# A change to a kernel

A Trainium2 kernel in Tile for eight cores. Each change is traced through the code before it is run; then its result is given, and at the end why.

## The inputs

From the reference program:

~~~python
kernel_name = 'mk_xattn_seq_d1_seqx_r4_2646a0'
~~~

The reference program's inputs, by name, type and shape, before any split over the cores:

~~~text
x: bfloat16 [2, 1024, 256]
ctx_1024: bfloat16 [2, 77, 256]
L0_xattn_sa_wq: bfloat16 [256, 256]
L0_xattn_sa_bq: bfloat16 [256]
L0_xattn_sa_wk: bfloat16 [256, 256]
L0_xattn_sa_bk: bfloat16 [256]
L0_xattn_sa_wv: bfloat16 [256, 256]
L0_xattn_sa_bv: bfloat16 [256]
L0_xattn_sa_wo: bfloat16 [256, 256]
L0_xattn_sa_bo: bfloat16 [256]
L0_xattn_ca_wq: bfloat16 [256, 256]
L0_xattn_ca_bq: bfloat16 [256]
L0_xattn_ca_wk: bfloat16 [256, 256]
L0_xattn_ca_bk: bfloat16 [256]
L0_xattn_ca_wv: bfloat16 [256, 256]
L0_xattn_ca_bv: bfloat16 [256]
L0_xattn_ca_wo: bfloat16 [256, 256]
L0_xattn_ca_bo: bfloat16 [256]
L0_xattn_ln1_g: bfloat16 [256]
L0_xattn_ln1_b: bfloat16 [256]
L0_xattn_ln2_g: bfloat16 [256]
L0_xattn_ln2_b: bfloat16 [256]
L0_xattn_ln3_g: bfloat16 [256]
L0_xattn_ln3_b: bfloat16 [256]
L0_xattn_router_w: bfloat16 [256, 8]
L0_xattn_router_b: bfloat16 [8]
L0_xattn_e_w1: bfloat16 [8, 256, 1024]
L0_xattn_e_b1: bfloat16 [8, 1024]
L0_xattn_e_w2: bfloat16 [8, 1024, 256]
L0_xattn_e_b2: bfloat16 [8, 256]
~~~

## The kernel

This version passes the check below.

~~~python
import numpy as np
import ml_dtypes
import concourse.bass as bass
import concourse.tile as tile
from concourse import mybir
BF = mybir.dt.bfloat16
F32 = mybir.dt.float32
U32 = mybir.dt.uint32
AF = mybir.ActivationFunctionType
ALU = mybir.AluOpType
D, H, HD, FF, E = 256, 16, 16, 1024, 8
SK = 77
CAP = 64
NEG = -1.0e30
def input_shard_spec():
    return {
        "x": ("core_a", None, None),
        "ctx_1024": ("core_a", None, None),
    }
def _tables():
    p = np.arange(128)
    cols = {}
    cols["i32"] = (p[:, None] == np.arange(32)[None, :]).astype(np.float32)
    cols["tri"] = (p[:, None] < p[None, :]).astype(np.float32) + 128.0 * np.eye(128)
    cols["iota"] = np.tile(128 + np.arange(CAP)[None, :], (128, 1))
    ind = np.zeros((128, 8, CAP))
    for f in range(8):
        ind[f, f, :] = 1.0
    cols["ind"] = ind.reshape(128, 8 * CAP)
    cols["mask8"] = np.where(p[:, None] // 16 == np.arange(8)[None, :], 0.25, 0.0)
    off, parts, o = {}, [], 0
    for k, v in cols.items():
        off[k] = (o, o + v.shape[1])
        o += v.shape[1]
        parts.append(v)
    tab = np.concatenate(parts, axis=1).astype(ml_dtypes.bfloat16)
    k = np.arange(128)
    msk = np.stack(
        [
            np.where((p[:, None] < 32) & (k[None, :] > 4 * p[:, None] + r), NEG, 0.0)
            for r in range(4)
        ]
    ).astype(ml_dtypes.bfloat16)
    return tab, off, msk, np.eye(128).astype(ml_dtypes.bfloat16)
def kernel(tc, ins, outs):
    nc = tc.nc
    I = {k.replace("L0_xattn_", ""): v[tuple(slice(None) for _ in v.shape)] for k, v in ins.items()}
    out = outs[0][:, :, :]
    tab_np, off, msk_np, id_np = _tables()
    tab_d = nc.inline_tensor(tab_np, name="ctab")
    msk_d = nc.inline_tensor(msk_np, name="cmask")
    id_d = nc.inline_tensor(id_np, name="cident")
    ET = mybir.EngineType
    psS_cm = tc.psum_pool(name="psS", bufs=4)
    with (
        tc.sbuf_pool(name="sb", bufs=1) as sb,
        tc.psum_pool(name="psC", bufs=1) as psC,
        tc.manual_schedule(engines={ET.Pool, ET.SP}),
    ):
        psS = psS_cm.__enter__()
        st, F, W, R = {}, {}, {}, {}
        def S(shape, dt=BF, name=None, bufs=None):
            return sb.tile(shape, dt, name=name, tag=name, bufs=bufs)
        def pbig(dt=F32, shape=(128, 512)):
            return psS.tile(list(shape), dt, name="big", tag="big")
        def pcb(dt=F32, shape=(128, 512)):
            return psC.tile(list(shape), dt, name="cb", tag="cb", bufs=2)
        def psm(shape, dt=F32, t=0):
            if t == 0:
                return psC.tile(shape, dt, name="sm", tag="sm")
            return st["psE"].tile(shape, dt, name="smb", tag="smb")
        x = I["x"][0]
        x_sb = S([128, 8, D], name="x_sb")
        xv = x.rearrange("(j p) d -> p j d", p=128)
        identt = S([128, 128], name="ident")
        ident = identt[:]
        nc.sync.dma_start(out=x_sb[:, 0:4, :], in_=xv[:, 0:4, :])
        nc.scalar.dma_start(out=identt[:], in_=id_d[:, :])
        def loadw(eng, name):
            t = S([128, 2, D], name=name)
            eng.dma_start(out=t[:], in_=I[name].rearrange("(k p) n -> p k n", p=128))
            W[name] = t
        cols = S([128, 16], name="cols")
        CN = ["sa_bq", "sa_bk", "ca_bq", "ca_bk", "ln1_g", "ln1_b", "ln2_g", "ln2_b"]
        def loadcol(eng, name):
            i = CN.index(name)
            with nc.allow_non_contiguous_dma(reason="small bias columns"):
                eng.dma_start(out=cols[:, 2 * i : 2 * i + 2], in_=I[name].rearrange("(k p) -> p k", p=128))
        def loadrow(eng, name, n=D):
            t = S([128, n], name=name + "_r")
            eng.dma_start(out=t[:], in_=I[name].unsqueeze(0).broadcast_to([128, n]))
            R[name] = t
        loadw(nc.scalar, "sa_wq")
        loadw(nc.sync, "sa_wk")
        loadcol(nc.gpsimd, "sa_bq")
        loadcol(nc.gpsimd, "sa_bk")
        tab = S([128, tab_np.shape[1]], name="tab")
        def T(k):
            return tab[:, off[k][0] : off[k][1]]
        zer = S([128, 512], name="zer")
        nc.vector.memset(zer[:], 0.0)
        dum = S([128, 1], F32, name="dum")
        nc.scalar.activation(dum[:], zer[:, 0:1], AF.Exp)
        nc.sync.dma_start(out=tab[:], in_=tab_d[:, :])
        r_act = nc.scalar.partition_id() % 4
        r_pe = nc.tensor.partition_id() % 4
        mskt = S([128, 128], name="mskt")
        nc.scalar.dma_start(out=mskt[:], in_=msk_d[bass.ds(r_act, 1)][0])
        nc.sync.dma_start(out=x_sb[:, 4:8, :], in_=xv[:, 4:8, :])
        loadw(nc.sync, "sa_wv")
        loadrow(nc.gpsimd, "sa_bv")
        xq = S([128, 2, D], name="xq")
        xqv = x.rearrange("(t p r) d -> r p t d", r=4, t=2)
        nc.scalar.dma_start(out=xq[:], in_=xqv[bass.ds(r_act, 1)][0])
        loadw(nc.sync, "sa_wo")
        ctx_sb = S([SK, D], name="ctx_sb")
        nc.sync.dma_start(out=ctx_sb[:], in_=I["ctx_1024"][0])
        for n in ["ca_wk", "ca_wv", "ca_wq", "ca_wo"]:
            loadw(nc.sync, n)
        V = S([128, 8, H, 17], name="V")
        V2 = S([SK, H, 17], name="V2")
        mhalf = S([128, 1], F32, name="mhalf")
        nc.gpsimd.memset(mhalf[:], -0.5)
        nc.gpsimd.memset(V[:, :, :, 16:17], 1.0)
        nc.gpsimd.memset(V2[:, :, 16:17], 1.0)
        loadrow(nc.gpsimd, "sa_bo")
        for n in ["ca_bk", "ca_bq", "ln1_g", "ln1_b", "ln2_g", "ln2_b"]:
            loadcol(nc.gpsimd, n)
        for n in ["ca_bv", "ln1_g", "ln1_b", "ca_bo", "ln2_g", "ln2_b", "ln3_g", "ln3_b"]:
            loadrow(nc.gpsimd, n)
        rw = S([128, 2, E], name="rw")
        nc.sync.dma_start(out=rw[:], in_=I["router_w"].rearrange("(k p) n -> p k n", p=128))
        loadrow(nc.sync, "router_b", E)
        b1t = S([128, E, 128], name="b1t")
        nc.vector.memset(b1t[:], 0.0)
        nc.sync.dma_start(out=b1t[0:8, :, :], in_=I["e_b1"].rearrange("e (f p) -> f e p", p=128))
        b1s = S([64, 128], name="b1s")
        nc.sync.dma_start(out=b1s[:], in_=I["e_b1"].rearrange("e (f p) -> (e f) p", p=128))
        w1, w2 = [], []
        for c in range(4):
            a = S([128, 2, 2, FF], name=f"w1_{c}")
            nc.sync.dma_start(out=a[:], in_=I["e_w1"][2 * c : 2 * c + 2].rearrange("e (k p) f -> p e k f", p=128))
            w1.append(a)
        b2t = S([128, 4, D], name="b2t")
        b2v = I["e_b2"].rearrange("(c h) d -> h c d", h=2)
        for hh in range(2):
            nc.sync.dma_start(out=b2t[64 * hh : 64 * hh + 64], in_=b2v[hh].unsqueeze(0).broadcast_to([64, 4, D]))
        for c in range(4):
            b = S([128, 2, 8, D], name=f"w2_{c}")
            nc.sync.dma_start(out=b[:], in_=I["e_w2"][2 * c : 2 * c + 2].rearrange("e (f p) d -> p e f d", p=128))
            w2.append(b)
        Pd = {}
        for d, nh in ((1, 4), (2, 8), (3, 16)):
            for h0 in range(0, H, nh):
                P = S([128, nh, 128], name=f"P{d}_{h0}")
                nc.vector.memset(P[:, :, 0 : 32 * d], 0.0)
                Pd[d, h0] = P
        colf = S([128, 16], F32, name="colf")
        mask8 = S([128, 8], F32, name="mask8")
        def C(name, k):
            i = 2 * CN.index(name) + k
            return colf[:, i : i + 1]
        wu = pbig()
        for i in range(6):
            nc.tensor.matmul(wu[:], zer[:, 0:128], zer[:], start=True, stop=True)
        xT = S([128, 2, 1024], name="xT")
        KT = S([128, 2, 1024], name="KT")
        QZ = S([128, 2, 2, 8, 128], name="QZ")
        Qs = S([128, 2, 2, 128], name="Qs")
        def x_transpose(hh):
            for k in range(2):
                ps = pcb(BF)
                for j in range(4):
                    nc.tensor.transpose(ps[:, j * 128 : (j + 1) * 128], x_sb[:, 4 * hh + j, k * 128 : (k + 1) * 128], ident)
                sl = slice(hh * 512, hh * 512 + 512)
                if k == 0:
                    nc.vector.tensor_copy(xT[:, k, sl], ps[:])
                else:
                    nc.scalar.copy(xT[:, k, sl], ps[:])
        def key_mm(hh, m):
            sl = slice(hh * 512, hh * 512 + 512)
            pk = pcb()
            for k in range(2):
                nc.tensor.matmul(pk[:], W["sa_wk"][:, k, m * 128 : (m + 1) * 128], xT[:, k, sl], start=(k == 0), stop=(k == 1))
            if hh == 0:
                nc.scalar.activation(KT[:, m, sl], pk[:], AF.Identity, bias=C("sa_bk", m))
            else:
                nc.vector.tensor_scalar(KT[:, m, sl], pk[:], C("sa_bk", m), None, ALU.add)
        def query_mm(t):
            ps = psm([128, 2, 128])
            for m in range(2):
                for k in range(2):
                    xTr = xT[:, k, t * 512 : (t + 1) * 512].rearrange("p (q r) -> p r q", r=4)[:, bass.ds(r_pe, 1), :]
                    nc.tensor.matmul(ps[:, m : m + 1, :], W["sa_wq"][:, k, m * 128 : (m + 1) * 128], xTr, start=(k == 0), stop=(k == 1))
            return ps
        def query_ev(t, m, ps):
            nc.vector.tensor_scalar(Qs[:, m, t, :], ps[:, m, :], C("sa_bq", m), None, ALU.add)
        def query_mask(t, m, eng):
            if eng is nc.gpsimd:
                for a in range(8):
                    eng.tensor_scalar(QZ[:, m, t, a, :], Qs[:, m, t, :], mask8[:, a : a + 1], 1.0, ALU.mult, ALU.mult)
            else:
                for h in range(2):
                    eng.tensor_tensor(QZ[:, m, t, 4 * h : 4 * h + 4], Qs[:, m, t, :].unsqueeze(1).broadcast_to([128, 4, 128]), T("mask8")[:, 4 * h : 4 * h + 4].unsqueeze(2).broadcast_to([128, 4, 128]), ALU.mult)
        def values(kb2):
            ps = pcb()
            for u in range(2):
                kb = kb2 * 2 + u
                for k in range(2):
                    nc.tensor.matmul(ps[:, 256 * u : 256 * u + 256], xT[:, k, kb * 128 : (kb + 1) * 128], W["sa_wv"][:, k, :], start=(k == 0), stop=(k == 1))
            bvb = R["sa_bv"][:].rearrange("p (h e) -> p h e", h=H)
            for u in range(2):
                nc.vector.tensor_tensor(V[:, kb2 * 2 + u, :, 0:16], ps[:, 256 * u : 256 * u + 256].rearrange("p (h e) -> p h e", h=H), bvb, ALU.add)
        def attn(t):
            nkb = 4 * t + 4
            offd = [(kb, 128, h0, 4) for h0 in range(0, H, 4) for kb in range(4 * t)]
            diag = [(4 * t, 128, h0, 4) for h0 in range(0, H, 4)]
            diag1 = [(4 * t + 1, 96, h0, 4) for h0 in range(0, H, 4)]
            if t == 0:
                units = diag[0:2] + diag1[0:2] + diag[2:4] + diag1[2:4]
            else:
                units = offd + diag + diag1
            units += [(4 * t + 2, 64, h0, 8) for h0 in (0, 8)] + [(4 * t + 3, 32, 0, 16)]
            def scores(u):
                kb, n, h0, nh = u
                dg = kb >= 4 * t
                Sp = pbig()
                i32 = T("i32").unsqueeze(1)
                o = Sp[:, 0 : nh * n].rearrange("p (a q) -> p a q", a=nh)
                for m in range(h0 // 8, (h0 + nh - 1) // 8 + 1):
                    a0 = max(h0, 8 * m)
                    a1 = min(h0 + nh, 8 * m + 8)
                    om = o[:, a0 - h0 : a1 - h0]
                    nc.tensor.matmul(om, KT[:, m, kb * 128 : (kb + 1) * 128], QZ[:, m, t, a0 - 8 * m : a1 - 8 * m, 128 - n :], start=True, stop=not dg)
                    if dg:
                        nc.tensor.matmul(om[:, :, 0:32], mskt[:], i32.broadcast_to([128, a1 - a0, 32]), start=False, stop=True)
                P = S([128, 4, 128], name="Pf", bufs=14) if n == 128 else Pd[(128 - n) // 32, h0]
                nc.scalar.activation(P[:, :, 128 - n :], o, AF.Exp)
                return P
            def pv(u, P):
                kb, n, h0, nh = u
                for a in range(nh):
                    nc.tensor.matmul(acc[:, h0 + a, :], P[:, a, :], V[:, kb, h0 + a, :], start=False, stop=(kb == nkb - 1), skip_group_check=True)
            def cost(u):
                return (u[1] * u[3] + 61) / 1200.0 + 0.01
            lag = 5 if t == 0 else 2
            N = len(units)
            Ps = [scores(u) for u in units[0:3]]
            yield 0.3
            done = 0
            i = 0
            while done < N:
                if i + 3 < N and i - done < 10:
                    Ps.append(scores(units[i + 3]))
                    if i + 4 == N:
                        st["sdone", t] = True
                    i += 1
                    adv = True
                elif i + 3 >= N and i < N:
                    i += 1
                    adv = True
                else:
                    adv = False
                if t == 0 or "accfree" in st:
                    if i >= lag and done == 0:
                        acc = psS.tile([128, H, 17], F32, name="acc", tag="acc", bufs=1)
                        st["acc", t] = acc
                        nc.tensor.matmul(acc[:], zer[:, 0:128], zer[:, 0:272].rearrange("p (h e) -> p h e", h=H), start=True, stop=False, skip_group_check=True)
                    for _ in range(2):
                        if i - done > lag or (i == N and done < N):
                            pv(units[done], Ps[done])
                            done += 1
                yield cost(units[i - 1]) if adv else 0.35
        def norm_proj(t, acc, wo, res, nm):
            rs = S([128, H], F32, name="rs" + nm)
            nc.vector.reciprocal(rs[:], acc[:, :, 16])
            on = S([128, H, HD], name="on" + nm)
            for k in range(2):
                hs = slice(8 * k, 8 * k + 8)
                nc.vector.tensor_tensor(on[:, hs, :], acc[:, hs, 0:16], rs[:, hs].unsqueeze(2).broadcast_to([128, 8, HD]), ALU.mult)
            if nm == "a0":
                st["accfree"] = True
            yield 0.9
            while "xr" not in st:
                yield 0.2
            ps = psm([128, 2, 128], BF, t=t)
            onf = on[:].rearrange("p h e -> p (h e)")
            for k in range(2):
                nc.tensor.transpose(ps[:, k, :], onf[:, k * 128 : (k + 1) * 128], ident)
            oT = S([128, 2, 128], name="oT" + nm)
            nc.vector.tensor_copy(oT[:], ps[:])
            yield 0.7
            pw = psm([128, D], t=t)
            nc.tensor.matmul(pw[:], ident, res, start=True, stop=False)
            for k in range(2):
                nc.tensor.matmul(pw[:], oT[:, k, :], wo[:, k, :], start=False, stop=(k == 1))
            st["pw"] = pw
        def ln_stats(y, nm):
            s6 = S([128, 6], F32, name="st" + nm)
            nc.vector.bn_stats(s6[:], y)
            mv = S([128, 2], F32, name="mv" + nm)
            nc.vector.bn_aggr(mv[:], s6[:])
            rstd = S([128, 1], F32, name="rstd" + nm)
            ve = S([128, 1], F32, name="ve" + nm)
            nc.vector.tensor_scalar(ve[:], mv[:, 1:2], 1e-5, None, ALU.add)
            nc.gpsimd.tensor_tensor(rstd[:], ve[:], mhalf[:], ALU.pow)
            return mv, rstd
        def ln_z(t, y, nm):
            mv, rstd = ln_stats(y[:], nm)
            z = S([128, D], name="z" + nm)
            for k in range(2):
                ks = slice(k * 128, k * 128 + 128)
                nc.vector.tensor_scalar(z[:, ks], y[:, ks], mv[:, 0:1], rstd[:], ALU.subtract, ALU.mult)
            yield 2.9
            ps = psm([128, 2, 128], BF, t=t)
            for k in range(2):
                nc.tensor.transpose(ps[:, k, :], z[:, k * 128 : (k + 1) * 128], ident)
            zT = S([128, 2, 128], name="zT" + nm)
            nc.vector.tensor_copy(zT[:], ps[:])
            st["z"] = (z, zT)
        def affine(z, g, b, nm):
            xg = S([128, D], F32, name="xg" + nm)
            nc.gpsimd.tensor_tensor(xg[:], z[:], R[g][:], ALU.mult)
            xn = S([128, D], name="xn" + nm)
            nc.gpsimd.tensor_tensor(xn[:], xg[:], b, ALU.add)
            return xn
        def cross(t, zT):
            nm = f"c{t}"
            q2 = S([128, 2, 128], name="q2" + nm)
            ps = psm([128, 2, 128], t=t)
            for m in range(2):
                for k in range(2):
                    nc.tensor.matmul(ps[:, m, :], F["wq"][:, k, m * 128 : (m + 1) * 128], zT[:, k, :], start=(k == 0), stop=(k == 1))
            for m in range(2):
                nc.vector.tensor_scalar(q2[:, m, :], ps[:, m, :], F["bq"][:, m : m + 1], None, ALU.add)
            yield 1.0
            P2 = S([SK, 16, 128], name=f"P2{t}")
            for g in range(4):
                Sp = pcb()
                for a in range(4):
                    nc.tensor.matmul(Sp[0:SK, a * 128 : (a + 1) * 128], K2[:, g // 2, 4 * (g % 2) + a, :], q2[:, g // 2, :], start=True, stop=True)
                st["lastexp"] = nc.scalar.activation(P2[:, 4 * g : 4 * g + 4, :].rearrange("p a q -> p (a q)"), Sp[0:SK], AF.Exp)
                yield 0.55 if g < 3 else 0.9
            acc = psm([128, H, 17], t=t)
            for m in range(2):
                for a in range(8):
                    nc.tensor.matmul(acc[:, m * 8 + a, :], P2[:, m * 8 + a, :], V2[:, m * 8 + a, :], start=True, stop=True)
            st["acc2"] = acc
        def route(t, z, zT, x2):
            nm = f"r{t}"
            ps = psm([128, E], t=t)
            for k in range(2):
                nc.tensor.matmul(ps[:], zT[:, k, :], F["rw"][:, k, :], start=(k == 0), stop=(k == 1))
            lg = S([128, E], F32, name="lg" + nm)
            nc.vector.tensor_tensor(lg[:], ps[:], F["rb"][:], ALU.add)
            mx = S([128, E], F32, name="mx" + nm)
            nc.vector.max(mx[:], lg[:])
            M = S([128, E], name="M" + nm)
            nc.vector.tensor_scalar(M[:], lg[:], mx[:, 1:2], None, ALU.is_ge)
            yield 0.9
            pp = psm([128, E], t=t)
            nc.tensor.matmul(pp[:], T("tri"), M[:], start=True, stop=True)
            Sel = S([128, E, CAP], name="Sel" + nm)
            for h in range(2):
                es = slice(4 * h, 4 * h + 4)
                nc.vector.tensor_tensor(Sel[:, es], T("iota").unsqueeze(1).broadcast_to([128, 4, CAP]), pp[:, es].unsqueeze(2).broadcast_to([128, 4, CAP]), ALU.is_equal)
            Xg = S([128, 2, E, CAP], name="Xg" + nm)
            st["Xg", t] = Xg
            yield 0.7
            pb = [pcb(), pcb()]
            for h in range(2):
                es = slice(4 * h, 4 * h + 4)
                cs = slice(256 * h, 256 * h + 256)
                for k in range(2):
                    nc.tensor.matmul(pb[k][:, cs], z[:, k * 128 : (k + 1) * 128], Sel[:, es].rearrange("p e s -> p (e s)"), start=True, stop=True)
                nc.vector.tensor_scalar(Xg[:, 0, es].rearrange("p e s -> p (e s)"), pb[0][:, cs], C("ln2_g", 0), C("ln2_b", 0), ALU.mult, ALU.add)
                nc.scalar.activation(Xg[:, 1, es].rearrange("p e s -> p (e s)"), pb[1][:, cs], AF.Identity, bias=C("ln2_b", 1), scale=C("ln2_g", 1))
            st["routed", t] = True
            yield 0.6
            dm = S([128, E], F32, name="dm" + nm)
            nc.vector.tensor_scalar(dm[:], mx[:], mx[:, 0:1], None, ALU.subtract)
            th = S([128, E], F32, name="th" + nm)
            nc.scalar.activation(th[:], dm[:], AF.Tanh, scale=0.5)
            yield 0.4
            num = S([128, E], F32, name="num" + nm)
            nc.vector.tensor_scalar(num[:], th[:], 1.0, None, ALU.add)
            den = S([128, E], F32, name="den" + nm)
            nc.vector.tensor_scalar(den[:], th[:], -1.0, 1.0, ALU.mult, ALU.add)
            rd = S([128, E], F32, name="rd" + nm)
            nc.vector.reciprocal(rd[:], den[:])
            ex = S([128, E], F32, name="ex" + nm)
            nc.vector.tensor_tensor(ex[:], num[:], rd[:], ALU.mult)
            yield 0.4
            sm = S([128, 1], F32, name="sm" + nm)
            nc.vector.reduce_sum(sm[:], ex[:], axis=mybir.AxisListType.X)
            rsm = S([128, 1], F32, name="rsm" + nm)
            nc.vector.reciprocal(rsm[:], sm[:])
            yield 0.3
            dd = S([128, 1], F32, name="dd" + nm)
            nc.vector.tensor_scalar(dd[:], ex[:, 1:2], ex[:, 0:1], rsm[:], ALU.subtract, ALU.mult)
            tt = S([128, 1], F32, name="tt" + nm)
            nc.scalar.activation(tt[:], dd[:], AF.Tanh, scale=-0.5)
            yield 0.5
            w2nd = S([128, 1], F32, name="wts" + nm)
            nc.vector.tensor_scalar(w2nd[:], tt[:], -0.5, 0.5, ALU.mult, ALU.add)
            f1 = S([128, E], F32, name="f1" + nm)
            nc.vector.tensor_scalar(f1[:], lg[:], mx[:, 0:1], tt[:], ALU.is_ge, ALU.mult)
            f2 = S([128, E], F32, name="f2" + nm)
            nc.vector.scalar_tensor_tensor(f2[:], M[:], w2nd[:], f1[:], ALU.mult, ALU.add)
            SW = S([128, E, CAP], name="SW" + nm)
            nc.gpsimd.tensor_tensor(SW[:], Sel[:], f2[:].unsqueeze(2).broadcast_to([128, E, CAP]), ALU.mult)
            yield 2.2
            pt = psm([128, 4, 128], BF, t=t)
            swf = SW[:].rearrange("p e s -> p (e s)")
            for c in range(4):
                nc.tensor.transpose(pt[:, c, :], swf[:, c * 128 : (c + 1) * 128], ident)
            SWT = S([128, 4, 128], name="SWT" + nm)
            nc.vector.tensor_copy(SWT[:], pt[:])
            st["SWT", t] = SWT
        def chain(t):
            yield from norm_proj(t, st["acc", t], W["sa_wo"], xr[:, t, :], f"a{t}")
            yield from ln_z(t, st["pw"], f"l1{t}")
            z1, z1T = st["z"]
            while "crossready" not in st:
                yield 0.2
            xr2 = affine(z1, "ln1_g", F["lb"][:], f"l1{t}")
            yield 0.4
            yield from cross(t, z1T)
            st["crossed", t] = True
            yield 0.5
            yield from norm_proj(t, st["acc2"], W["ca_wo"], xr2[:], f"b{t}")
            yield from ln_z(t, st["pw"], f"l2{t}")
            z2, z2T = st["z"]
            x2 = affine(z2, "ln2_g", R["ln2_b"][:], f"l2{t}")
            st["x2", t] = x2
            yield 0.4
            yield from route(t, z2, z2T, x2)
        def moe(t):
            nm = f"m{t}"
            hT = {}
            def up(e):
                c, u = divmod(e, 2)
                if u == 0:
                    hT[c] = S([128, 2, 8, CAP], name=f"hT_{c}")
                ph = psE.tile([128, 8, CAP], F32, name="ph", tag="ph", bufs=3)
                pe_bias = t == 0 or e < 3
                if pe_bias:
                    nc.tensor.matmul(ph[:].rearrange("p f s -> p (f s)"), b1t[:, e, :], T("ind"), start=True, stop=False, skip_group_check=True)
                for f in range(8):
                    for k in range(2):
                        nc.tensor.matmul(ph[:, f, :], w1[c][:, u, k, f * 128 : (f + 1) * 128], Xg[:, k, e, :], start=(k == 0 and not pe_bias), stop=(k == 1), skip_group_check=pe_bias)
                if pe_bias:
                    g = nc.scalar.activation(hT[c][:, u], ph[:], AF.Gelu)
                    if t == 0 and e == 0:
                        tc.add_manual_dep(g.ins, st["lastexp"].ins.name, mybir.DependencyInfo(mybir.DependencyClass.NoSync, mybir.DependencyReason.DATA), reason="one table switch")
                    return
                hb = S([128, 8, CAP], F32, name="hb", bufs=3)
                nc.vector.tensor_tensor(hb[:], ph[:], F["b1"][:, e * 8 : e * 8 + 8].unsqueeze(2).broadcast_to([128, 8, CAP]), ALU.add)
                nc.scalar.activation(hT[c][:, u], hb[:], AF.Gelu)
            def down(c):
                pe = psE.tile([128, D], F32, name="pe", tag="pe", bufs=1)
                for f in range(8):
                    for u in range(2):
                        nc.tensor.matmul(pe[64 * u : 64 * u + 64, :], hT[c][:, u, f, :], w2[c][:, u, f, :], start=(f == 0), stop=(f == 7), skip_group_check=True)
                eo = S([128, D], name=f"eo_{c}")
                nc.vector.tensor_tensor(eo[:], pe[:], b2t[:, c, :], ALU.add)
                return eo
            def scatter(c, eo):
                nc.tensor.matmul(st["py", t][:], st["SWT", t][:, c, :], eo[:], start=False, stop=(c == 3), skip_group_check=True)
            Xg = st["Xg", t]
            dt = 0.62
            for e in range(4):
                up(e)
                yield dt
            py = psm([128, D])
            st["py", t] = py
            nc.tensor.matmul(py[:], ident, st["x2", t][:], start=True, stop=False, skip_group_check=True)
            prev = None
            for c in range(4):
                eo = down(c)
                yield 1.2
                for e in (2 * c + 4, 2 * c + 5):
                    if e < 8:
                        up(e)
                        yield dt
                if prev is not None:
                    scatter(*prev)
                prev = (c, eo)
            yield 0.3
            scatter(*prev)
            mv, rstd = ln_stats(py[:], nm)
            t1 = S([128, D], F32, name="t1" + nm)
            nc.vector.scalar_tensor_tensor(t1[:], py[:], mv[:, 0:1], R["ln3_g"][:], ALU.subtract, ALU.mult)
            yo = S([128, D], name="yo" + nm)
            nc.vector.scalar_tensor_tensor(yo[:], t1[:], rstd[:], R["ln3_b"][:], ALU.mult, ALU.add)
            st["yo", t] = yo
        def gather(t):
            yo = st["yo", t]
            ev = S([128, 8, D], name=f"every{t}")
            with tc.collective(replica_groups=[list(range(8))], shared_outs=[ev[:]], sems=1) as cc:
                (recv,) = cc.sems
                cc.remote_dma_broadcast_einops(ev[:], yo[:], remote_sem=recv, repeat="R p f -> S p R f")
                cc.wait_inc(recv, 16, acquire=[ev[:]])
            ov = out.rearrange("b (t p r) d -> t p b (r d)", t=2, r=4)[t]
            nc.sync.dma_start(out=ov, in_=ev[:].rearrange("p (b r) d -> p b (r d)", b=2))
        xr = S([128, 2, D], name="xr")
        ctxT = S([128, 2, SK], name="ctxT")
        K2s = S([128, 2, SK], name="K2s")
        K2 = S([128, 2, 8, SK], name="K2")
        def second_half():
            pq = query_mm(1)
            query_ev(1, 0, pq)
            query_mask(1, 0, nc.vector)
            query_ev(1, 1, pq)
            query_mask(1, 1, nc.gpsimd)
            yield 1.6
            values(0)
            yield 0.8
            values(1)
            yield 1.0
            nc.vector.tensor_copy(colf[:, 4:16], cols[:, 4:16])
            F["wq"] = S([128, 2, D], name="wqf")
            F["rw"] = S([128, 2, E], name="rwf")
            F["bq"] = S([128, 2], F32, name="bqf")
            F["rb"] = S([128, E], F32, name="rbf")
            for k in range(2):
                nc.vector.tensor_scalar(F["wq"][:, k, :], W["ca_wq"][:, k, :], C("ln1_g", k), None, ALU.mult)
                nc.vector.tensor_scalar(F["rw"][:, k, :], rw[:, k, :], C("ln2_g", k), None, ALU.mult)
            for t in range(2):
                nc.gpsimd.tensor_tensor(xr[:, t, :], xq[:, t, :], R["sa_bo"][:], ALU.add)
            st["xr"] = True
            F["lb"] = S([128, D], F32, name="lb")
            ps = pcb(BF, (128, 2, 512))
            for k in range(2):
                nc.tensor.transpose(ps[:, k, 0:SK], ctx_sb[:, k * 128 : (k + 1) * 128], ident[0:SK, 0:SK])
            nc.vector.tensor_copy(ctxT[:], ps[:, :, 0:SK])
            yield 0.8
            ps = pcb()
            for m in range(2):
                for k in range(2):
                    nc.tensor.matmul(ps[:, m * 256 : m * 256 + SK], W["ca_wk"][:, k, m * 128 : (m + 1) * 128], ctxT[:, k, :], start=(k == 0), stop=(k == 1))
            for m in range(2):
                nc.vector.tensor_scalar(K2s[:, m, :], ps[:, m * 256 : m * 256 + SK], C("ca_bk", m), None, ALU.add)
            for m in range(2):
                nc.vector.tensor_tensor(K2[:, m], K2s[:, m, :].unsqueeze(1).broadcast_to([128, 8, SK]), T("mask8").unsqueeze(2).broadcast_to([128, 8, SK]), ALU.mult)
            nc.gpsimd.tensor_tensor(F["lb"][:], R["ln1_b"][:], R["ca_bo"][:], ALU.add)
            yield 0.8
            ps = pcb()
            for k in range(2):
                nc.tensor.matmul(ps[0:SK, 0:D], ctxT[:, k, :], W["ca_wv"][:, k, :], start=(k == 0), stop=(k == 1))
            nc.vector.tensor_tensor(V2[:, :, 0:16], ps[0:SK, 0:D].rearrange("p (h e) -> p h e", h=H), R["ca_bv"][0:SK, :].rearrange("p (h e) -> p h e", h=H), ALU.add)
            yield 0.8
            ps = pcb()
            cb_ = 2 * CN.index("ln1_b")
            for m in range(2):
                for k in range(2):
                    nc.tensor.matmul(ps[:, m : m + 1], W["ca_wq"][:, k, m * 128 : (m + 1) * 128], cols[:, cb_ + k : cb_ + k + 1], start=(k == 0), stop=(k == 1))
            nc.vector.tensor_tensor(F["bq"][:], ps[:, 0:2], colf[:, 4:6], ALU.add)
            cb_ = 2 * CN.index("ln2_b")
            for k in range(2):
                nc.tensor.matmul(ps[:, 256 : 256 + E], cols[:, cb_ + k : cb_ + k + 1].broadcast_to([128, 128]), rw[:, k, :], start=(k == 0), stop=(k == 1))
            nc.vector.tensor_tensor(F["rb"][:], ps[:, 256 : 256 + E], R["router_b"][:], ALU.add)
            yield 0.8
            ps = pcb(BF, (128, 2, 512))
            nc.tensor.transpose(ps[:, 0, 0:64], b1s[:], ident[0:64, 0:64])
            F["b1"] = S([128, 64], F32, name="b1c")
            nc.vector.tensor_copy(F["b1"][:], ps[:, 0, 0:64])
            st["crossready"] = True
            yield 0.8
            key_mm(1, 0)
            yield 0.8
            key_mm(1, 1)
            yield 0.9
            values(2)
            yield 0.9
            values(3)
            yield 0.9
        def run(streams, until=None):
            while streams and not (until and until()):
                s = min(streams, key=lambda v: v[0])
                try:
                    s[0] += next(s[1])
                except StopIteration:
                    streams.remove(s)
                    st["end", id(s[1])] = s[0]
                    st["now"] = s[0]
            return streams
        x_transpose(0)
        nc.vector.tensor_copy(colf[:, 0:4], cols[:, 0:4])
        pq = query_mm(0)
        query_ev(0, 0, pq)
        query_mask(0, 0, nc.vector)
        query_ev(0, 1, pq)
        query_mask(0, 1, nc.vector)
        nc.vector.tensor_copy(mask8[:], T("mask8"))
        for m in range(2):
            key_mm(0, m)
        x_transpose(1)
        a0 = attn(0)
        sh = [0.5, second_half()]
        ss = [[0.0, a0], sh]
        run(ss, lambda: ("sdone", 0) in st)
        a1 = attn(1)
        ss.append([ss[0][0] + 0.3, a1])
        run(ss, lambda: not any(v[1] is a0 for v in ss))
        c0 = [st["now"], chain(0)]
        ss.append(c0)
        run(ss, lambda: not any(v[1] is a1 for v in ss))
        now = st["now"]
        psS_cm.__exit__(None, None, None)
        with tc.psum_pool(name="psE", bufs=1, reuse_waits="tile") as psE:
            st["psE"] = psE
            ss.append([now, chain(1)])
            run(ss)
            for t in range(2):
                run([[0.0, moe(t)]])
                gather(t)
~~~

## The check

Each version is built for the chip and then run in the instruction-level simulator with its race detector on. The run must end, and the outputs must be finite and agree with the reference within bounds. A version can fail by a data race, a semaphore race, a deadlock, NaN or inf, wrong values, a read of memory that it has not written, or a refusal by the build. The simulator fills memory that was never written with NaN and refuses most reads of bytes that still belong to an earlier tile. Tile gives a tile its slot at its first write; tiles of one tag take their slots in the order in which the code first writes them, while other ready work may be reordered; a deadlock over slots is found when the kernel is built.

## Change 1, to the kernel above

~~~diff
--- before.py
+++ after.py
@@ -10,6 +10,7 @@
 ALU = mybir.AluOpType
 D, H, HD, FF, E = 256, 16, 16, 1024, 8
 SK = 77
+RS_LO, RS_HI = 1.0e-25, 1.0e25
 CAP = 64
 NEG = -1.0e30
 def input_shard_spec():
@@ -41,15 +42,18 @@
             for r in range(4)
         ]
     ).astype(ml_dtypes.bfloat16)
-    return tab, off, msk, np.eye(128).astype(ml_dtypes.bfloat16)
+    j = np.arange(512)
+    mrow = np.stack([np.where(j[None, :] > 4 * p[:, None] + r, NEG, 0.0) for r in range(4)]).astype(ml_dtypes.bfloat16)
+    return tab, off, msk, np.eye(128).astype(ml_dtypes.bfloat16), mrow
 def kernel(tc, ins, outs):
     nc = tc.nc
     I = {k.replace("L0_xattn_", ""): v[tuple(slice(None) for _ in v.shape)] for k, v in ins.items()}
     out = outs[0][:, :, :]
-    tab_np, off, msk_np, id_np = _tables()
+    tab_np, off, msk_np, id_np, mrow_np = _tables()
     tab_d = nc.inline_tensor(tab_np, name="ctab")
     msk_d = nc.inline_tensor(msk_np, name="cmask")
     id_d = nc.inline_tensor(id_np, name="cident")
+    mrow_d = nc.inline_tensor(mrow_np, name="cmrow")
     ET = mybir.EngineType
     psS_cm = tc.psum_pool(name="psS", bufs=4)
     with (
@@ -120,6 +124,8 @@
         V = S([128, 8, H, 17], name="V")
         V2 = S([SK, H, 17], name="V2")
         mhalf = S([128, 1], F32, name="mhalf")
+        onec = S([128, 1], F32, name="onec")
+        nc.gpsimd.memset(onec[:], 1.0)
         nc.gpsimd.memset(mhalf[:], -0.5)
         nc.gpsimd.memset(V[:, :, :, 16:17], 1.0)
         nc.gpsimd.memset(V2[:, :, 16:17], 1.0)
@@ -274,6 +280,7 @@
         def norm_proj(t, acc, wo, res, nm):
             rs = S([128, H], F32, name="rs" + nm)
             nc.vector.reciprocal(rs[:], acc[:, :, 16])
+            st["rs" + nm] = rs
             on = S([128, H, HD], name="on" + nm)
             for k in range(2):
                 hs = slice(8 * k, 8 * k + 8)
@@ -334,7 +341,7 @@
             for m in range(2):
                 nc.vector.tensor_scalar(q2[:, m, :], ps[:, m, :], F["bq"][:, m : m + 1], None, ALU.add)
             yield 1.0
-            P2 = S([SK, 16, 128], name=f"P2{t}")
+            P2 = S([SK, 16, 128], name="P2c")
             for g in range(4):
                 Sp = pcb()
                 for a in range(4):
@@ -346,6 +353,32 @@
                 for a in range(8):
                     nc.tensor.matmul(acc[:, m * 8 + a, :], P2[:, m * 8 + a, :], V2[:, m * 8 + a, :], start=True, stop=True)
             st["acc2"] = acc
+        def combine(mx, nm):
+            dm = S([128, E], F32, name="dm" + nm)
+            nc.vector.tensor_scalar(dm[:], mx[:], mx[:, 0:1], None, ALU.subtract)
+            th = S([128, E], F32, name="th" + nm)
+            nc.scalar.activation(th[:], dm[:], AF.Tanh, scale=0.5)
+            yield 0.4
+            num = S([128, E], F32, name="num" + nm)
+            nc.vector.tensor_scalar(num[:], th[:], 1.0, None, ALU.add)
+            den = S([128, E], F32, name="den" + nm)
+            nc.vector.tensor_scalar(den[:], th[:], -1.0, 1.0, ALU.mult, ALU.add)
+            rd = S([128, E], F32, name="rd" + nm)
+            nc.vector.reciprocal(rd[:], den[:])
+            ex = S([128, E], F32, name="ex" + nm)
+            nc.vector.tensor_tensor(ex[:], num[:], rd[:], ALU.mult)
+            yield 0.4
+            sm = S([128, 1], F32, name="sm" + nm)
+            nc.vector.reduce_sum(sm[:], ex[:], axis=mybir.AxisListType.X)
+            rsm = S([128, 1], F32, name="rsm" + nm)
+            nc.vector.reciprocal(rsm[:], sm[:])
+            yield 0.3
+            dd = S([128, 1], F32, name="dd" + nm)
+            nc.vector.tensor_scalar(dd[:], ex[:, 1:2], ex[:, 0:1], rsm[:], ALU.subtract, ALU.mult)
+            tt = S([128, 1], F32, name="tt" + nm)
+            nc.scalar.activation(tt[:], dd[:], AF.Tanh, scale=-0.5)
+            yield 0.5
+            st["tt"] = tt
         def route(t, z, zT, x2):
             nm = f"r{t}"
             ps = psm([128, E], t=t)
@@ -377,30 +410,8 @@
                 nc.scalar.activation(Xg[:, 1, es].rearrange("p e s -> p (e s)"), pb[1][:, cs], AF.Identity, bias=C("ln2_b", 1), scale=C("ln2_g", 1))
             st["routed", t] = True
             yield 0.6
-            dm = S([128, E], F32, name="dm" + nm)
-            nc.vector.tensor_scalar(dm[:], mx[:], mx[:, 0:1], None, ALU.subtract)
-            th = S([128, E], F32, name="th" + nm)
-            nc.scalar.activation(th[:], dm[:], AF.Tanh, scale=0.5)
-            yield 0.4
-            num = S([128, E], F32, name="num" + nm)
-            nc.vector.tensor_scalar(num[:], th[:], 1.0, None, ALU.add)
-            den = S([128, E], F32, name="den" + nm)
-            nc.vector.tensor_scalar(den[:], th[:], -1.0, 1.0, ALU.mult, ALU.add)
-            rd = S([128, E], F32, name="rd" + nm)
-            nc.vector.reciprocal(rd[:], den[:])
-            ex = S([128, E], F32, name="ex" + nm)
-            nc.vector.tensor_tensor(ex[:], num[:], rd[:], ALU.mult)
-            yield 0.4
-            sm = S([128, 1], F32, name="sm" + nm)
-            nc.vector.reduce_sum(sm[:], ex[:], axis=mybir.AxisListType.X)
-            rsm = S([128, 1], F32, name="rsm" + nm)
-            nc.vector.reciprocal(rsm[:], sm[:])
-            yield 0.3
-            dd = S([128, 1], F32, name="dd" + nm)
-            nc.vector.tensor_scalar(dd[:], ex[:, 1:2], ex[:, 0:1], rsm[:], ALU.subtract, ALU.mult)
-            tt = S([128, 1], F32, name="tt" + nm)
-            nc.scalar.activation(tt[:], dd[:], AF.Tanh, scale=-0.5)
-            yield 0.5
+            yield from combine(mx, nm)
+            tt = st["tt"]
             w2nd = S([128, 1], F32, name="wts" + nm)
             nc.vector.tensor_scalar(w2nd[:], tt[:], -0.5, 0.5, ALU.mult, ALU.add)
             f1 = S([128, E], F32, name="f1" + nm)
@@ -417,6 +428,25 @@
             SWT = S([128, 4, 128], name="SWT" + nm)
             nc.vector.tensor_copy(SWT[:], pt[:])
             st["SWT", t] = SWT
+            G = S([128, 73], F32, name="G")
+            nc.gpsimd.tensor_copy(G[:, 0:8], M[:])
+            for i, k in enumerate("ab"):
+                rs = st[f"rs{k}{t}"]
+                nc.gpsimd.tensor_scalar(G[:, 8 + 32 * i : 24 + 32 * i], rs[:], RS_LO, None, ALU.is_ge)
+                nc.gpsimd.tensor_scalar(G[:, 24 + 32 * i : 40 + 32 * i], rs[:], RS_HI, None, ALU.is_le)
+            ms = S([128, 1], F32, name="ms")
+            nc.vector.reduce_sum(ms[:], M[:], axis=mybir.AxisListType.X)
+            nc.gpsimd.tensor_scalar(G[:, 72:73], ms[:], 2.0, None, ALU.is_equal)
+            pf = psm([1, 73], t=t)
+            nc.tensor.matmul(pf[:], onec[:], G[:], start=True, stop=True)
+            ok = S([1, 73], F32, name="ok")
+            nc.vector.tensor_scalar(ok[:, 0:8], pf[:, 0:8], CAP + 0.5, None, ALU.is_le)
+            nc.vector.tensor_scalar(ok[:, 8:73], pf[:, 8:73], 127.5, None, ALU.is_ge)
+            okm = S([1, 1], F32, name="okm")
+            nc.vector.tensor_reduce(okm[:], ok[:], axis=mybir.AxisListType.X, op=ALU.min)
+            oki = S([1, 1], mybir.dt.int32, name=f"oki{t}")
+            nc.vector.tensor_copy(oki[:], okm[:])
+            st["ok", t] = oki
         def chain(t):
             yield from norm_proj(t, st["acc", t], W["sa_wo"], xr[:, t, :], f"a{t}")
             yield from ln_z(t, st["pw"], f"l1{t}")
@@ -472,7 +502,7 @@
             for e in range(4):
                 up(e)
                 yield dt
-            py = psm([128, D])
+            py = psm([128, D], t=t)
             st["py", t] = py
             nc.tensor.matmul(py[:], ident, st["x2", t][:], start=True, stop=False, skip_group_check=True)
             prev = None
@@ -494,6 +524,138 @@
             yo = S([128, D], name="yo" + nm)
             nc.vector.scalar_tensor_tensor(yo[:], t1[:], rstd[:], R["ln3_b"][:], ALU.mult, ALU.add)
             st["yo", t] = yo
+        def drain(g):
+            for _ in g:
+                pass
+        def exact_tile(t):
+            psE = st["psE"]
+            def row_max(parts, n):
+                mx = S([128, 2], F32, name="emx")
+                for c, p in enumerate(parts):
+                    nc.vector.reduce_max(mx[:, c : c + 1], p[:, 0:n], axis=mybir.AxisListType.X)
+                mm = S([128, 1], F32, name="emm")
+                nc.vector.reduce_max(mm[:], mx[:, 0 : len(parts)], axis=mybir.AxisListType.X)
+                nm = S([128, 1], F32, name="enm")
+                nc.vector.tensor_scalar(nm[:], mm[:], -1.0, None, ALU.mult)
+                return nm
+            mrow = S([128, 512], name="mrow")
+            nc.scalar.dma_start(out=mrow[:], in_=mrow_d[bass.ds(r_act, 1)][0])
+            acc = psE.tile([128, H, 17], F32, name="pe", tag="pe", bufs=1)
+            for h in range(H):
+                m, a = divmod(h, 8)
+                sc = []
+                for c in range(t + 1):
+                    s = pcb()
+                    nc.tensor.matmul(s[:], QZ[:, m, t, a, :], KT[:, m, 512 * c : 512 * c + 512], start=True, stop=(c < t))
+                    if c == t:
+                        nc.tensor.matmul(s[:], ident, mrow[:], start=False, stop=True)
+                    sc.append(s)
+                nm = row_max(sc, 512)
+                for c in range(t + 1):
+                    P = S([128, 4, 128], name="Pf", bufs=14)
+                    nc.scalar.activation(P[:].rearrange("p a q -> p (a q)"), sc[c][:], AF.Exp, bias=nm[:])
+                    pt = psE.tile([128, 4, 128], BF, name="ph", tag="ph", bufs=3)
+                    for j in range(4):
+                        nc.tensor.transpose(pt[:, j, :], P[:, j, :], ident)
+                    PT = S([128, 4, 128], name="Pf", bufs=14)
+                    nc.vector.tensor_copy(PT[:], pt[:])
+                    for j in range(4):
+                        kb = 4 * c + j
+                        nc.tensor.matmul(acc[:, h, :], PT[:, j, :], V[:, kb, h, :], start=(kb == 0), stop=(kb == 4 * t + 3), skip_group_check=True)
+            drain(norm_proj(0, acc, W["sa_wo"], xr[:, t, :], f"a{t}"))
+            drain(ln_z(0, st["pw"], f"l1{t}"))
+            z1, z1T = st["z"]
+            xr2 = affine(z1, "ln1_g", F["lb"][:], f"l1{t}")
+            q2 = S([128, 2, 128], name=f"q2c{t}")
+            ps = psm([128, 2, 128])
+            for m in range(2):
+                for k in range(2):
+                    nc.tensor.matmul(ps[:, m, :], F["wq"][:, k, m * 128 : (m + 1) * 128], z1T[:, k, :], start=(k == 0), stop=(k == 1))
+            for m in range(2):
+                nc.vector.tensor_scalar(q2[:, m, :], ps[:, m, :], F["bq"][:, m : m + 1], None, ALU.add)
+            acc2 = psE.tile([128, H, 17], F32, name="pe", tag="pe", bufs=1)
+            for h in range(H):
+                m, a = divmod(h, 8)
+                s = pcb()
+                nc.tensor.matmul(s[:, 0:SK], q2[:, m, :], K2[:, m, a, :], start=True, stop=True)
+                nm = row_max([s], SK)
+                P = S([128, 4, 128], name="Pf", bufs=14)
+                nc.scalar.activation(P[:, 0, 0:SK], s[:, 0:SK], AF.Exp, bias=nm[:])
+                pt = psE.tile([128, 4, 128], BF, name="ph", tag="ph", bufs=3)
+                nc.tensor.transpose(pt[0:SK, 0, :], P[:, 0, 0:SK], ident)
+                PT = S([128, 4, 128], name="Pf", bufs=14)
+                nc.vector.tensor_copy(PT[0:SK, 0, :], pt[0:SK, 0, :])
+                nc.tensor.matmul(acc2[:, h, :], PT[0:SK, 0, :], V2[:, h, :], start=True, stop=True)
+            drain(norm_proj(0, acc2, W["ca_wo"], xr2[:], f"b{t}"))
+            drain(ln_z(0, st["pw"], f"l2{t}"))
+            z2, z2T = st["z"]
+            x2 = affine(z2, "ln2_g", R["ln2_b"][:], f"l2{t}")
+            x2T = S([128, 2, 128], name=f"oTb{t}")
+            for k in range(2):
+                nc.vector.tensor_scalar(x2T[:, k, :], z2T[:, k, :], C("ln2_g", k), C("ln2_b", k), ALU.mult, ALU.add)
+            nm = f"r{t}"
+            ps = psm([128, E])
+            for k in range(2):
+                nc.tensor.matmul(ps[:], z2T[:, k, :], F["rw"][:, k, :], start=(k == 0), stop=(k == 1))
+            lg = S([128, E], F32, name="lg" + nm)
+            nc.vector.tensor_tensor(lg[:], ps[:], F["rb"][:], ALU.add)
+            mx = S([128, E], F32, name="mx" + nm)
+            nc.vector.max(mx[:], lg[:])
+            drain(combine(mx, nm))
+            tt = st["tt"]
+            io = T("iota")[:, 0:8]
+            oh = []
+            cur = lg
+            for i in range(2):
+                ge = S([128, E], F32, name=f"ege{i}")
+                nc.vector.tensor_scalar(ge[:], cur[:], mx[:, i : i + 1], -1000.0, ALU.is_ge, ALU.mult)
+                ix = S([128, E], F32, name="eix")
+                nc.vector.tensor_tensor(ix[:], ge[:], io, ALU.add)
+                mi = S([128, 1], F32, name="emi")
+                nc.vector.tensor_reduce(mi[:], ix[:], axis=mybir.AxisListType.X, op=ALU.min)
+                o = S([128, E], F32, name=f"eoh{i}")
+                nc.vector.tensor_scalar(o[:], ix[:], mi[:], None, ALU.is_equal)
+                oh.append(o)
+                if i == 0:
+                    cur = S([128, E], F32, name="ecur")
+                    nc.vector.scalar_tensor_tensor(cur[:], o[:], -3.0e38, lg[:], ALU.mult, ALU.add)
+            wt = S([128, 2], F32, name="ewt")
+            nc.vector.tensor_scalar(wt[:, 0:1], tt[:], 0.5, 0.5, ALU.mult, ALU.add)
+            nc.vector.tensor_scalar(wt[:, 1:2], tt[:], -0.5, 0.5, ALU.mult, ALU.add)
+            f1 = S([128, E], F32, name="f1" + nm)
+            nc.vector.tensor_scalar(f1[:], oh[1][:], wt[:, 1:2], None, ALU.mult)
+            f2 = S([128, E], F32, name="f2" + nm)
+            nc.vector.scalar_tensor_tensor(f2[:], oh[0][:], wt[:, 0:1], f1[:], ALU.mult, ALU.add)
+            ac = S([128, D], F32, name=f"xgl1{t}")
+            nc.vector.tensor_copy(ac[:], x2[:])
+            tmp = S([128, D], F32, name=f"xgl2{t}")
+            for e in range(E):
+                c, u = divmod(e, 2)
+                b2r = S([128, 512], name="mrow")
+                nc.sync.dma_start(out=b2r[:, 0:D], in_=I["e_b2"][e : e + 1, :].broadcast_to([128, D]))
+                hx = S([128, 8, 128], name=f"hT_{e % 4}")
+                for g in range(2):
+                    ph = psE.tile([128, 4, 128], F32, name="ph", tag="ph", bufs=3)
+                    for j in range(4):
+                        f = 4 * g + j
+                        for k in range(2):
+                            nc.tensor.matmul(ph[:, j, :], w1[c][:, u, k, f * 128 : (f + 1) * 128], x2T[:, k, :], start=(k == 0), stop=(k == 1))
+                    for j in range(4):
+                        f = 4 * g + j
+                        nc.scalar.activation(hx[:, f, :], ph[:, j, :], AF.Gelu, bias=F["b1"][:, e * 8 + f : e * 8 + f + 1])
+                pe = psE.tile([128, D], F32, name="pe", tag="pe", bufs=1)
+                for f in range(8):
+                    nc.tensor.matmul(pe[:], hx[:, f, :], w2[c][:, u, f, :], start=(f == 0), stop=(f == 7))
+                nc.vector.tensor_tensor(tmp[:], pe[:], b2r[:, 0:D], ALU.add)
+                nc.vector.scalar_tensor_tensor(ac[:], tmp[:], f2[:, e : e + 1], ac[:], ALU.mult, ALU.add)
+            mv, rstd = ln_stats(ac[:], f"m{t}")
+            t1 = S([128, D], F32, name=f"t1m{t}")
+            nc.vector.scalar_tensor_tensor(t1[:], ac[:], mv[:, 0:1], R["ln3_g"][:], ALU.subtract, ALU.mult)
+            nc.vector.scalar_tensor_tensor(st["yo", t][:], t1[:], rstd[:], R["ln3_b"][:], ALU.mult, ALU.add)
+        def guard(t):
+            ok = nc.values_load(st["ok", t][0:1, 0:1], min_val=0, max_val=1)
+            with tc.If(ok < 1):
+                exact_tile(t)
         def gather(t):
             yo = st["yo", t]
             ev = S([128, 8, D], name=f"every{t}")
@@ -612,6 +774,12 @@
             st["psE"] = psE
             ss.append([now, chain(1)])
             run(ss)
-            for t in range(2):
-                run([[0.0, moe(t)]])
-                gather(t)
+            run([[0.0, moe(0)]])
+            m1 = moe(1)
+            for _ in range(4):
+                next(m1)
+            guard(0)
+            gather(0)
+            drain(m1)
+            guard(1)
+            gather(1)
~~~

### Trace

1. The diff, in order.
   - `RS_LO, RS_HI` are constants. `_tables` returns a fifth value, the array `mrow`, of shape [4,128,512], which goes to DRAM as `cmrow`.
   - `onec` is a [128,1] F32 SBUF tile set by a Pool memset.
   - `norm_proj` keeps `rs` in `st`.
   - `P2{t}` becomes the tag `P2c`, so two tiles share one slot.
   - `combine` takes over the softmax-weight lines of `route`.
   - The end of `route` writes `G`, `ms`, `pf` (tag sm or smb), `ok`, `okm` and `oki{t}`.
   - `py` moves to `psm(..., t=t)`.
   - `drain`, `exact_tile` and `guard` are new. They use the tags cb, pe, ph, sm, Pf, mrow, `hT_{e % 4}` and names from the main path, inside `tc.If`.
   - The tail runs moe(0), four steps of moe(1), `guard(0)`, `gather(0)`, the rest of moe(1), `guard(1)` and `gather(1)`.

2. PSUM. Does the fallback need more than eight banks? psC holds cb with two slots and sm with one, which is three. psE holds smb 1, ph 3 and pe 1, which is five. `exact_tile` adds no tag. Its `acc` under pe is 16*17*4 = 1088 bytes, within one 2 KiB bank. The total is eight, as before.

3. SBUF growth. `P2c` saves 16*128*2 = 4096 bytes. `mrow` costs 1024, and `G`, `ok` and the one-hot tiles cost a few hundred bytes more. `hx` is 8*128*2 = 2048 bytes, equal to `hT_{c}` at 2*8*64*2. The net growth is not positive, so space is no concern.

4. `P2c`. Can the second cross block on the first? The slot is freed by the `acc` matmuls of `cross(0)`, traced right after its fourth group. chain(0) starts before chain(1), so `cross(1)` first writes after those readers are in the stream. Those matmuls depend on nothing from chain(1). No cycle shows here.

5. The flag operands. `G` is F32 and written in full: columns 0:8, 8:24, 24:40, 40:56, 56:72 and 72. Pool writes only SBUF from SBUF sources (`M`, `rs`, `ms`). `pf` is fp32 [1,73] and is read by VectorE. `onec` is memset before use. All 73 columns of `ok` are written before the min. `oki{t}` is int32 under its own name per t, so the flag of t=0 survives route(1). The operands are defined.

6. `py` under smb for t=1. Would `route(1)` still hold smb? `pt` is released by the `SWT` copy and `pf` by the two `ok` writes. Four calls of `next(m1)` stop at the fourth `yield dt`, one line before `py = psm([128, D], t=t)`. So `py` of t=1 is not live across `guard(0)`, and `exact_tile(0)` may use sm freely after moe(0) has read its own `py` through `t1`.

7. What is live when `guard(0)` is traced? First trip of m1: e=0 gives c=0, u=0, so `hT[0]` is made with `name=f"hT_{c}"`, tag hT_0. e=1 fills its second half. e=2 makes `hT[1]`, tag hT_1, and e=3 fills it. Their only readers are in `down(c)`: `nc.tensor.matmul(pe[...], hT[c][:, u, f, :], ...)`, which m1 reaches only in `drain(m1)`, after `guard(0)` and `gather(0)`. So hT_0 and hT_1, each with one slot (pool `bufs=1`), hold data still to be read.

8. Does `exact_tile(0)` want those slots? The line is `hx = S([128, 8, 128], name=f"hT_{e % 4}")`. e=0 asks for hT_0, e=1 for hT_1, e=2 for hT_2, e=3 for hT_3, e=4 for hT_0 again, and e=7 for hT_3. hT_2 and hT_3 are free, their last readers being moe(0)'s `down(2)` and `down(3)`. The first write to hT_0 is the Gelu with g=0, j=0, e=0. It needs the release of m1's `hT[0]`, which needs `down(0)` of m1.

9. Could the scheduler bring `down(0)` of m1 forward, ahead of the If? `down` first writes `pe = psE.tile(..., tag="pe", bufs=1)`. In code order the pe tiles run: moe(0)'s four, then `acc`, `acc2` and eight `pe` of `exact_tile(0)`, then `down(0)` of m1. Tiles of one tag are first written in that order, so m1's pe comes after the last pe of `exact_tile(0)`, at e=7. That one reads `hx` of e=7 and sits behind the hT_0 use at e=0. Also, the body of `tc.If` is scheduled as one unit, so no outside matmul can go between its instructions.

10. The cycle, then: `hx` (e=0) waits for m1 `hT[0]` to be released; that waits for `down(0)` of m1; that waits for the pe slot after the fallback's pe tiles; those come after `hx` (e=0). Whether the flag is 0 or 1 at run time does not matter, since the slots are allocated while the kernel is built. hT_1 at e=1 forms the same cycle.

11. The other tags at `guard(0)`. ph: the fourth m1 tile was read by `hb` at e=3, and the first three by Gelu, all traced. Pf is free after the attention. `xgl10`, `xgl20`, `oTb0`, `f1r0` and `xnl20` have only readers traced before, the last being the identity matmul into `py` in moe(0). The overwrite of `st["yo", 0]` inside the If comes before `gather(0)`. None of these waits on later code.

12. `guard(1)` comes after `drain(m1)`, so all four hT tags are released by then. At t=1 `sc` holds two cb tiles, equal to `bufs=2`, and both are read by the exps before the next head. This place closes, and the fault is only in the t=0 call.

13. Weighing: legality, space and initialisation close on the printed lines. The slot cycle on hT_0 follows from the four early `up` calls and the tag `hT_{e % 4}`, holds on every schedule, and arises at build time before any value is computed. The forecast is a deadlock over slots.

Verdict before the run: it deadlocks (chance of passing: 4 in 100).

### Result

The version deadlocked.

~~~text
concourse.bass_interp.DeadlockException: Deadlock detected!
Tile hT_0_2213 (needed by I-1480, BassTileConditionalBlock from kernel.py::657) is waiting for a slot of tag 'hT_0' (without tag= or offset=, a tile's tag is its name) of pool 'sb' (bufs=1); all of that tag's slots are held by hT_0_1387.
If the tiles on a line above must be live at the same time, raise bufs= for their tag or give some of them another tag.
Core 0, ins I-2544, InstRemoteDMABroadcastHostgenTriggerAnt from kernel.py::662 deadlocked waiting for instruction I-1480, BassTileConditionalBlock from kernel.py::657 to start in instruction I-2544
Core 0, ins I-2545, InstRegisterAlu from kernel.py::662 deadlocked waiting for instruction I-2544, InstRemoteDMABroadcastHostgenTriggerAnt from kernel.py::662 to start in instruction I-2545
Core 0, ins I-2546, InstRemoteDMABroadcastHostgenTriggerAnt from kernel.py::664 deadlocked waiting for instruction I-2541, InstTensorScalarPtr from kernel.py::654 to complete in instruction I-2546
Core 0, ins I-2546, InstRemoteDMABroadcastHostgenTriggerAnt from kernel.py::664 deadlocked waiting for instruction I-2544, InstRemoteDMABroadcastHostgenTriggerAnt from kernel.py::662 to complete in instruction I-2546
Core 0, ins I-2546, InstRemoteDMABroadcastHostgenTriggerAnt from kernel.py::664 deadlocked waiting for instruction I-2545, InstRegisterAlu from kernel.py::662 to start in instruction I-2546
Core 0, ins I-2547, InstRemoteWaitInc from kernel.py::665 deadlocked waiting for instruction I-2546, InstRemoteDMABroadcastHostgenTriggerAnt from kernel.py::664 to complete in instruction I-2547
Core 0, ins I-2547, InstRemoteWaitInc from kernel.py::665 deadlocked waiting for instruction I-2544, InstRemoteDMABroadcastHostgenTriggerAnt from kernel.py::662 to start in instruction I-2547
Core 0, ins I-2548, InstDMACopy from kernel.py::667 deadlocked waiting for instruction I-2547, InstRemoteWaitInc from kernel.py::665 to complete in instruction I-2548
[cut]
~~~

## Trying a fix

Steps 7 to 10 found it: hT_0_2213, needed by block I-1480 (line 657), is the `hx` of e=0, and the holder hT_0_1387 is `hT[0]` of m1. The printed part, cut after I-2548, omits hT_1. The fallback must rotate over hT_2 and hT_3 only.

~~~diff
--- before.py
+++ after.py
@@ -634,5 +634,5 @@
                 b2r = S([128, 512], name="mrow")
                 nc.sync.dma_start(out=b2r[:, 0:D], in_=I["e_b2"][e : e + 1, :].broadcast_to([128, D]))
-                hx = S([128, 8, 128], name=f"hT_{e % 4}")
+                hx = S([128, 8, 128], name=f"hT_{2 + e % 2}")
                 for g in range(2):
                     ph = psE.tile([128, 4, 128], F32, name="ph", tag="ph", bufs=3)
~~~

At `guard(0)` hT_2 and hT_3 have no reader left after moe(0), and m1 first writes them only in `drain(m1)`, so neither waits on later code; at `guard(1)` all four tags are free. Sizes match at 2048 bytes, so space is unchanged. The early `up` calls stay. The risk is a fault hidden so far, in the flag load, in building the conditional block, or in the race check around it. Chance of passing: 80 in 100.

The patched version passed the check.

The run confirms that the block gets its slots from hT_2 and hT_3. It does not show that the body of `exact_tile` was executed, and the patched version was not run on a chip. The patch cures the fault and keeps the four early `up` calls. In the fallback `hx` now waits for the last reader of the one two experts back, where before it was four back. "must rotate over hT_2 and hT_3 only" is too strong: any tag with room for `hx`, free at both guards and not otherwise used in the block, would do.

## Why change 1 failed

The deciding rule is that a tag with `bufs=1` has one slot, which a later tile gets only after the last reader of the earlier one. It comes from the pool line and the message. The `pe` link comes from the code and the rule that tiles of one tag are first written in code order. Before the change each moe(t) ran to its end before the next began, and no conditional block asked for these tags.

On a chip. The build stops while the instructions are being ordered, so no program exists and nothing reaches a chip.

The trace in hindsight. Steps 7 to 10 decided it and hold. The message names the tag, the holding tile and the block; that the holder is `hT[0]` of m1 and the waiting tile the `hx` of e=0 is read from the code. The part shown names neither `pe` nor hT_1, so those links of steps 9 and 10 rest on the code.

Step 4 argued the order of the two `cross` streams from the start order of the chains and did not trace the stream times. The patched version keeps the shared `P2c`, the four early `next(m1)` calls and all of `guard`, and it passes, so no slot cycle or space fault is left there for the check. It also bears out step 8 on hT_2 and hT_3 at `guard(0)`, and step 12 on the same two tags at `guard(1)`. The release of hT_0 and hT_1 before `guard(1)` rests on the code, since the block no longer asks for them.

No printed line tells whether the flag was ever 0, so the pass does not show that the values computed in `exact_tile` are right. Recounted: eight PSUM banks, 73 columns of `G`, 2048 bytes per partition for `hx`.

To carry over. When a conditional block borrows single-slot tags from a generator that has been partly advanced before it, list the tiles live at that point and find whether each last reader is traced before the block or after it. One traced after it closes a cycle if something, as the order of the `pe` tiles does here, keeps it behind the block.
